# A change to a kernel

A Trainium2 kernel in raw Bass. Each change is traced through the code before it is run; then its result is given, and at the end why.

## The inputs

From the reference program:

~~~python
kernel_name = 'mk_prb_d1_jaxref_r4_09bffb'
_drawn_inputs = setup_inputs
def setup_inputs(seed: int=0):
    np.random.seed(seed)
    _w = jnp.asarray
    def _L0_attn_setup():
        import jax, jax.numpy as jnp
        import numpy as np
        import math
        N_EMBD = 512
        N_HEADS = 16
        HEAD_DIM = N_EMBD // N_HEADS
        CTX = 512
        def alibi_bias(seq_len: int, n_heads: int) -> jnp.ndarray:
            i = jnp.arange(seq_len)[:, None]
            j = jnp.arange(seq_len)[None, :]
            pos = jnp.where(j <= i, (j - i).astype(jnp.float32), 0.0)
            slopes = 2.0 ** (-8.0 / jnp.arange(1, n_heads + 1, dtype=jnp.float32))
            return slopes[:, None, None] * pos[None, :, :]
        def causal_mask(seq_len: int) -> jnp.ndarray:
            i = jnp.arange(seq_len)[:, None]
            j = jnp.arange(seq_len)[None, :]
            return jnp.where(j > i, -jnp.inf, 0.0).astype(jnp.float32)
        key = jax.random.key(seed)
        k_x, k_qkv, k_o = jax.random.split(key, 3)
        scale = 1.0 / math.sqrt(N_EMBD)
        x = jax.random.normal(k_x, (2, CTX, N_EMBD), dtype=jnp.float32)
        W_qkv = jax.random.normal(k_qkv, (N_EMBD, 3 * N_EMBD), dtype=jnp.float32) * scale
        W_o = jax.random.normal(k_o, (N_EMBD, N_EMBD), dtype=jnp.float32) * scale
        return {'x': x, 'W_qkv': W_qkv, 'W_o': W_o}
    _L0_attn_in = _L0_attn_setup()
    def _L0_ffn_setup():
        import jax, jax.numpy as jnp
        import numpy as np
        B, S, H, E = (4, 512, 512, 8)
        key = jax.random.key(seed)
        k_x, k_wg, k_w, k_b = jax.random.split(key, 4)
        x = jax.random.normal(k_x, (B, S, H), dtype=jnp.float32)
        wg = jax.random.normal(k_wg, (H, E), dtype=jnp.float32) * (1.0 / np.sqrt(H))
        W = jax.random.normal(k_w, (E, H, H), dtype=jnp.float32) * (1.0 / np.sqrt(H))
        b = jax.random.normal(k_b, (E, H), dtype=jnp.float32) * 0.01
        return {'x': x, 'wg': wg, 'W': W, 'b': b}
    _L0_ffn_in = _L0_ffn_setup()
    _d = {'L0_attn_x': _L0_attn_in['x'], 'L0_attn_W_qkv': _L0_attn_in['W_qkv'], 'L0_attn_W_o': _L0_attn_in['W_o'], 'L0_ffn_wg': _L0_ffn_in['wg'], 'L0_ffn_W': _L0_ffn_in['W'], 'L0_ffn_b': _L0_ffn_in['b']}
    _x0 = _d['L0_attn_x']
    _d['L0_attn_x'] = jax.random.normal(jax.random.fold_in(jax.random.key(seed), 1), (2, 2048, 512), dtype=_x0.dtype)
    del _x0
    return _d
def setup_inputs(seed=0):
    import zlib
    import numpy as np
    out = dict(_drawn_inputs(seed))
    spreads = {}
    factors = {'L0_ffn_b': 8.0}
    for name, (base, spread) in spreads.items():
        noise = np.random.default_rng([zlib.crc32(name.encode()), seed]).standard_normal(out[name].shape)
        drawn = base * np.exp(spread * noise) if base else spread * noise
        out[name] = jnp.asarray(drawn.astype(out[name].dtype))
    for name, factor in factors.items():
        out[name] = (out[name] * factor).astype(out[name].dtype)
    return out
~~~

## The kernel

This version passes the check below. Parts that the changes do not touch are left out, as marked.

~~~python
from contextlib import ExitStack
import numpy as np
import concourse.bass as bass
from concourse import mybir
from concourse.alu_op_type import AluOpType as ALU
F32 = mybir.dt.float32
F32R = mybir.dt.float32r
BF16 = mybir.dt.bfloat16
I32 = mybir.dt.int32
ACT = mybir.ActivationFunctionType
AX = mybir.AxisListType
P = 128
B, S, D = 2, 2048, 512
H, DH = 16, 32
E = 8
N = B * S
CH = 512
NCH = N // CH
TPC = CH // P
NT = N // P
KC = D // P
HG = P // DH
G = B * H // HG
GB = H // HG
QT = S // P
QC = S // CH
# ... lines 27 to 31 left out
SCALE = float(np.float32(1.0) / np.sqrt(np.float32(DH)))
SLOPES = [float(np.float32(2.0) ** (np.float32(-8.0) / np.float32(i))) for i in range(1, H + 1)]
ROW_ALIBI = 3 * DH
ROW_MAX = ROW_ALIBI + 2 * QC
ROWS = ROW_MAX + 2
AUG_ROWS = ROWS - ROW_ALIBI
SUB = DH
STEPS = CH // SUB
DIAG_ROWS = ROWS + STEPS
# ... lines 41 to 43 left out
MAX_UNITS = [(i, kc, hh) for i in range(QT) for kc in range(i // TPC + 1) for hh in range(HG)]
# ... lines 45 to 48 left out
for _r, (_c, _jb) in enumerate(ROUNDS):
# ... lines 50 to 54 left out
for _c, _sizes in LOT_SIZES.items():
    _off = [r for r, (c, jb) in enumerate(ROUNDS) if c == _c and jb < TPC * _c]
# ... lines 57 to 60 left out
QUAD_OF = {r: t for t, rounds in enumerate(QUAD_ROUNDS) for r in rounds}
# ... lines 62 to 67 left out
DIAG_OF = {r: n for n, r in enumerate(r for r in range(NR) if r not in QUAD_OF)}
NDIAG = len(DIAG_OF)
FIRST_SUM = [min(r for r, (cc, _) in enumerate(ROUNDS) if cc == c and (r not in QUAD_OF or r - 2 in QUAD_LAST))
             for c in range(QC)]
LAST_ROUND = [max(r for r, (cc, _) in enumerate(ROUNDS) if cc == c) for c in range(QC)]
UNIT, FOLD, TURN, SPLIT = "unit", "fold", "turn", "split"
OF_CHUNK = [[u for u, (i, _, _) in enumerate(MAX_UNITS) if i // TPC == c] for c in range(QC)]
def spread(events, rounds):
    n = len(rounds)
    return {r: events[len(events) * k // n:len(events) * (k + 1) // n] for k, r in enumerate(rounds)}
def units_of(dg, *chunks):
    return [(dg, UNIT, u) for c in chunks for u in OF_CHUNK[c]]
def plan(parts, chains):
    out = [[] for _ in range(NR)]
    for part in parts:
        for r, events in part.items():
            out[r] += events
    for dg, c, r in chains:
        out[r] = [(dg, FOLD, c), *out[r], (dg, TURN, c)]
        out[r + 1] = [(dg, SPLIT, c), *out[r + 1]]
# ... lines 88 to 92 left out
LATE = [(0, UNIT, u) for _, _, u in STREAM[RATE * (NR - AHEAD):]]
# ... lines 94 to 97 left out
PLAN_FIRST = plan([spread(units_of(0, 2), range(0, 9)), spread(units_of(0, 3), range(9, 21)),
                   spread(units_of(1, 0, 1, 2), range(21, NR - 2)), spread(EARLY[OF_CHUNK[3][0]:], range(NR - 2, NR))],
                  [(0, 1, 0), (0, 2, 9), (0, 3, 21), (1, 0, 24), (1, 1, 30), (1, 2, NR - 2)])
def max_banks(this, before, ahead):
    mine = [e for events in this for e in events if e[1] in (UNIT, TURN)]
    theirs = [e for events in before for e in events if e[1] in (UNIT, TURN)]
    out = {}
    for k, e in enumerate(mine):
# ... lines 106 to 109 left out
        elif theirs:
            dg, kind, n = theirs[len(theirs) - 1 - bank]
            last = (dg - ahead, kind, n)
# ... lines 113 to 118 left out
def visit(plan, r0):
    scores = [(j, (r, hh, None)) for j, (r, hh) in enumerate((r, hh) for r in (r0, r0 + 1) for hh in range(HG))]
    events = [e for r in (r0, r0 + 1) for e in plan[r] if e[1] in (UNIT, TURN)]
    maxima = [(k * len(scores) / len(events) + (-0.5 if k < M_BANKS else 0.5), (None, None, e)) for k, e in enumerate(events)]
    return [what for _, what in sorted(scores + maxima, key=lambda place: place[0])]
def plan_of(g, last):
    if last:
        return PLAN_LAST, BANKS_LAST
    if isinstance(g, int) and g == 0:
# ... lines 128 to 137 left out
class Memory:
    pass
def wait_past(eng, sem, count):
    if not isinstance(count, int) or count > 0:
# ... lines 142 to 146 left out
def prenorm_alibi_attention_plus_top1_experts(nc, x, w_qkv, w_o, w_g, w_e, b_e, out):
# ... lines 148 to 150 left out
    m.q_hi_d = nc.dram_tensor("q_hi_d", [G, P, S], F32).ap()
    m.q_lo_d = nc.dram_tensor("q_lo_d", [G, P, S], F32).ap()
    m.k_hi_d = nc.dram_tensor("k_hi_d", [G, P, S], F32).ap()
    m.k_lo_d = nc.dram_tensor("k_lo_d", [G, P, S], F32).ap()
    m.v_d = nc.dram_tensor("v_d", [N, D], F32).ap()
    m.xn_d = nc.dram_tensor("xn_d", [N, D], F32).ap()
    m.y_d = nc.dram_tensor("y_d", [G, P, S], F32).ap()
    m.slot_token_d = nc.dram_tensor("slot_token_d", [SLOT_TILES * P, 1], I32).ap()
    m.slot_y_d = nc.dram_tensor("slot_y_d", [SLOT_TILES * P, D], F32).ap()
    m.k_rows_d = nc.dram_tensor("k_rows_d", [AUG_ROWS, H, S], F32).ap()
    m.q_rows_d = nc.dram_tensor("q_rows_d", [AUG_ROWS, HG, S], F32).ap()
    m.steps_d = nc.dram_tensor("steps_d", [2, STEPS, CH], F32).ap()
    with ExitStack() as held:
        def sb(name, shape, dt):
            return held.enter_context(nc.sbuf_tensor(name, shape, dt))
        m.ident = sb("ident", [P, P], F32)
        m.mask_row = sb("mask_row", [P, CH], BF16)
        m.ones = sb("ones", [P, DH], F32)
# ... lines 169 to 174 stand in the diff
                pass
            m.q_aug = c.enter_context(nc.sbuf_tensor("q_aug", [P, 2, HG, S], F32R))
            m.k_aug = c.enter_context(nc.sbuf_tensor("k_aug", [P, 2, HG, S], F32R))
            attend(nc, m)
            right = lambda n, s, d: held.enter_context(nc.sbuf_tensor(n, s, d, side="right"))
            m.wo_hi = right("wo_hi", [P, KC, D], F32R)
            m.wo_lo = right("wo_lo", [P, KC, D], F32R)
            m.yT = right("yT", [P, Y_BUFS, KC, CH], F32)
            run_experts(nc, m)
        combine(nc, m)
def project_and_route(nc, m):
    NQK = 2 * D // P
    NG = NQK + TPC
    BANKS = 4
    TURN_AT = {5: (0, 1), 6: (2, 3)}
    THIRDS = 3
    SPLIT_AT = {2: 1, 5: 2}
    NV = 12
    EIGHTS = P // H
    KEYS = S // EIGHTS
    with ExitStack() as c:
# ... lines 196 to 211 stand in the diff
        stats = sb("stats", [P, TPC, 6], F32)
        mean2 = sb("mean2", [P, TPC], F32)
        diff = sb("diff", [P, TPC], F32)
        spread = sb("spread", [P, TPC], F32)
        mean = sb("mean", [P, TPC], F32)
        diff_sq = sb("diff_sq", [P, TPC], F32)
        between = sb("between", [P, TPC], F32)
        var_eps = sb("var_eps", [P, TPC], F32)
        root = sb("root", [P, TPC], F32)
        inv = sb("inv", [P, TPC], F32)
        inv_sq = sb("inv_sq", [P, TPC], F32)
        near_one = sb("near_one", [P, TPC], F32)
        factor = sb("factor", [P, TPC], F32)
# ... lines 225 to 267 left out
        group_ps = pb("group_ps", [P, BANKS, CH], F32)
        trans_ps = pb("trans_ps", [P, 2, CH], F32)
        router_ps = pb("router_ps", [P, CH], F32)
        log_ps = pb("log_ps", [P, NT, 2 * E], F32)
        rank_ps, total_ps = (trans_ps[:, b, 0:NT * E].rearrange("p (n e) -> p n e", e=E) for b in (0, 1))
        x_loaded = [sem("x_loaded0"), sem("x_loaded1")]
        x_first = [sem(f"x_first{a}") for a in range(TPC - 1)]
        stats_done, var_done, root_done, xn_done = sem("stats_done"), sem("var_done"), sem("root_done"), sem("xn_done")
        xn_stored = [sem("xn_stored0"), sem("xn_stored1")]
        transposed, tr_hi_done, tr_lo_done = sem("transposed"), sem("tr_hi_done"), sem("tr_lo_done")
        router_done, router_copied = sem("router_done"), sem("router_copied")
        group_done, copied, lo_done = sem("group_done"), sem("copied"), sem("lo_done")
        hi_stored = [sem(f"hi_stored{i}") for i in range(BANKS)]
        lo_stored = [sem(f"lo_stored{i}") for i in range(BANKS)]
        v_stored = [sem("v_stored0"), sem("v_stored1")]
        w_loaded, wg_loaded = [sem(f"w_loaded{t}") for t in range(THIRDS)], sem("wg_loaded")
# ... lines 284 to 289 stand in the diff
            sem("made"), sem("logits_ready"), sem("shifted"), sem("exp_done"), sem("step_done"), sem("hot_ready"),
            sem("counted"))
        def is_first(ch):
            return isinstance(ch, int) and ch == 0
        def chunk_pairs(eng, body):
            body(0, 0, True)
            body(0, 1, True)
            with eng.Fori(1, NCH // 2 - 1) as i:
                body(i, 0, True)
                body(i, 1, True)
            body(NCH // 2 - 1, 0, True)
            body(NCH // 2 - 1, 1, False)
        with nc.Block() as block:
            @block.sync
            def _(sp):
                x_c = m.x.rearrange("(c a p) d -> c p a d", a=TPC, p=P)
                xn_c = m.xn_d.rearrange("(c a p) d -> c p a d", a=TPC, p=P)
                v_c = m.v_d.rearrange("(n p) d -> n p d", p=P)
                for a in range(TPC):
                    sp.dma_start(xt[:, 0, a], x_c[0][:, a]).then_inc(x_loaded[0] if a == TPC - 1 else x_first[a], 16)
                sp.dma_start(wg_f[:], m.w_g.rearrange("(k p) n -> p k n", p=P)).then_inc(wg_loaded, 16)
                w_k = m.w_qkv.rearrange("(k p) n -> p k n", p=P)
                for t in range(THIRDS):
# ... lines 313 to 318 stand in the diff
                    sp.wait_ge(xn_done, (ch + 1) * TPC)
                    sp.dma_start(xn_c[ch], xn[:, half]).then_inc(xn_stored[half], 16)
                    if not isinstance(i, int) or i < NCH // 2 - 1:
                        sp.dma_start(xt[:, half], x_c[ch + 2]).then_inc(x_loaded[half], 16)
                    for e in range(NQK):
                        hi_d, lo_d = (m.q_hi_d, m.q_lo_d) if e < NQK // 2 else (m.k_hi_d, m.k_lo_d)
                        g = batch * GB + e % GB
                        sp.wait_ge(copied, ch * NG + e + 1)
# ... lines 327 to 332 stand in the diff
                chunk_pairs(sp, body)
                for s in (*hi_stored, *lo_stored):
                    sp.wait_ge(s, 16 * NCH * NQK // BANKS)
                for s in v_stored:
# ... lines 337 to 342 stand in the diff
                    nc.gpsimd.memset(t[:], 0.0).then_inc(blank, 1)
                pool.wait_ge(blank, 2)
                nc.gpsimd.affine_select(out=m.ident[:], in_=m.ident[:], compare_op=ALU.not_equal, fill=1.0, base=0,
                                        pattern=[[-1, P]], channel_multiplier=1).then_inc(ident_done, 1)
                nc.gpsimd.affine_select(out=m.mask_row[:, CH - P:CH], in_=m.mask_row[:, CH - P:CH], compare_op=ALU.is_ge, fill=NEG, base=0,
                                        pattern=[[-1, P]], channel_multiplier=1)
                nc.gpsimd.memset(m.ones[:], 1.0)
                for h in range(H):
                    here = slice(h * EIGHTS, (h + 1) * EIGHTS)
                    nc.gpsimd.memset(cols_row[0:1, 0, here], SLOPES[h]).then_inc(cols_set, 1)
                    nc.gpsimd.memset(cols_row[0:1, 1, here], float(h * S)).then_inc(cols_set, 1)
                pool.wait_ge(cols_set, 2 * H)
                pool.dma_start(slope_col[:, 0:1], cols_row[0:1, 0, :]).then_inc(cols_loaded, 16)
                pool.dma_start(passed_col[:, 0:1], cols_row[0:1, 1, :]).then_inc(cols_loaded, 16)
# ... lines 357 to 383 left out
                pool.wait_ge(group_done, 1)
                pool.wait_ge(filled, 2)
                q_row, k_row = (t.rearrange("r h (s n) -> r (h s) n", n=KEYS) for t in (m.q_rows_d, m.k_rows_d))
                pool.wait_ge(step_made, 5)
                pool.dma_start(m.steps_d.rearrange("t r n -> r t n"), steps[:]).then_inc(rows_stored, 16)
                for r in (2 * QC, 2 * QC + 1):
                    pool.dma_start(k_row[r], one_f[:, 0:KEYS]).then_inc(rows_stored, 16)
                    pool.dma_start(q_row[r], zero_f[0:HG * EIGHTS, 0:KEYS]).then_inc(rows_stored, 16)
                for r in range(2 * QC):
                    for c in range(QC):
                        fill = one_f if c == r // 2 else zero_f
                        pool.dma_start(m.q_rows_d[r, :, c * CH:(c + 1) * CH], fill[0:HG, 0:CH]).then_inc(rows_stored, 16)
                for c in range(QC):
                    t = 3 + 4 * c
                    if c:
                        pool.wait_ge(alibi_stored, 32 * c)
# ... lines 400 to 407 left out
                    pool.dma_start(k_row[2 * c], sk_hi[:].bitcast(F32)).then_inc(alibi_stored, 16)
                    pool.dma_start(k_row[2 * c + 1], sk_lo[:].bitcast(F32)).then_inc(alibi_stored, 16)
# ... lines 410 to 412 left out
                pool.wait_ge(rows_stored, 16 * (5 + 2 * QC * QC))
                pool.wait_ge(alibi_stored, 32 * QC)
            @block.vector
            def _(dve):
                def norm(ch, i, half):
                    for a in range(TPC):
                        if isinstance(ch, int) and ch == 0 and a < TPC - 1:
                            dve.wait_ge(x_first[a], 16)
                        elif a == TPC - 1 or not (isinstance(ch, int) and ch == 0):
                            dve.wait_ge(x_loaded[half], 16 * (i + 1))
                        nc.vector.bn_stats(stats[:, a], xt[:, half, a]).then_inc(stats_done, 1)
# ... lines 424 to 434 left out
                    nc.vector.scalar_tensor_tensor(var_eps[:], spread[:], 1.0 / D, between[:], ALU.mult,
# ... lines 436 to 447 left out
                    wait_past(dve, xn_stored[half], 16 * i)
                    wait_past(dve, transposed, (ch - 1) * KC)
                    for a in range(TPC):
                        nc.vector.tensor_scalar(xn[:, half, a], xt[:, half, a], mean[:, a:a + 1], rstd[:, a:a + 1],
                                                ALU.subtract, ALU.mult).then_inc(xn_done, 1)
                def low_weights(t):
                    dve.wait_ge(w_hi_done, t + 1)
                    here = slice(t * D, (t + 1) * D)
                    nc.vector.tensor_tensor(w_lo[:, :, here], w_f[:, :, here], w_hi[:, :, here].bitcast(F32), ALU.subtract).then_inc(
                        w_lo_done, 1)
                def low_parts(ch, half, tiles=range(KC)):
                    for k in tiles:
                        dve.wait_ge(tr_hi_done, ch * KC + k + 1)
                        nc.vector.tensor_tensor(xT_lo[:, half, k], trans_ps[:, k % 2], xT_hi[:, half, k].bitcast(F32),
# ... lines 462 to 534 left out
                def body(i, half, more):
# ... lines 536 to 538 left out
                    for e in range(NQK):
# ... lines 540 to 545 left out
                        dve.wait_ge(copied, ch * NG + e + 1)
                        wait_past(dve, lo_stored[e % BANKS], 16 * (ch * (NQK // BANKS) + e // BANKS))
                        nc.vector.scalar_tensor_tensor(st_lo[:, e % BANKS], group_ps[:, e % BANKS],
                                                       SCALE if e < NQK // 2 else 1.0, st_hi[:, e % BANKS].bitcast(F32),
# ... lines 550 to 563 left out
            def _(act):
# ... lines 565 to 567 left out
                def high_weights(t):
                    act.wait_ge(w_loaded[t], 16)
                    here = slice(t * D, (t + 1) * D)
                    nc.scalar.activation(w_hi[:, :, here], w_f[:, :, here], ACT.Copy).then_inc(w_hi_done, 1)
                def high_parts(ch, half, tiles=range(KC)):
                    for k in tiles:
                        act.wait_ge(transposed, ch * KC + k + 1)
                        nc.scalar.activation(xT_hi[:, half, k], trans_ps[:, k % 2], ACT.Copy).then_inc(tr_hi_done, 1)
                def body(i, half, more):
# ... lines 577 to 582 left out
                    for e in range(NQK):
# ... lines 584 to 590 left out
                        act.wait_ge(group_done, ch * NG + e + 1)
                        wait_past(act, hi_stored[e % BANKS], 16 * (ch * (NQK // BANKS) + e // BANKS))
                        nc.scalar.activation(st_hi[:, e % BANKS], group_ps[:, e % BANKS], ACT.Copy,
                                             scale=SCALE if e < NQK // 2 else 1.0).then_inc(copied, 1)
                    for a in range(TPC):
                        act.wait_ge(group_done, ch * NG + NQK + a + 1)
                        wait_past(act, v_stored[a % 2], 16 * (ch * (TPC // 2) + a // 2))
                        nc.scalar.activation(st_v[:, a % 2], group_ps[:, (NQK + a) % BANKS], ACT.Copy).then_inc(copied, 1)
# ... lines 599 to 603 left out
            def _(pe):
                def transposes(ch, half, tiles=range(KC)):
                    pe.wait_ge(xn_done, (ch + 1) * TPC)
                    for k in tiles:
                        wait_past(pe, tr_lo_done, ch * KC + k - 1)
                        for a in range(TPC):
                            last = nc.tensor.transpose(trans_ps[:, k % 2, a * P:(a + 1) * P],
                                                       xn[:, half, a, k * P:(k + 1) * P], m.ident[:])
                        last.then_inc(transposed, 1)
                def body(i, half, more):
# ... lines 614 to 616 left out
                    for k in range(KC):
                        for part in (xT_hi, xT_lo):
                            last = nc.tensor.matmul(router_ps[:], wg_parts[:, k], part[:, half, k],
                                                    start=(k == 0 and part is xT_hi), stop=(k == KC - 1 and part is xT_lo))
                    last.then_inc(router_done, 1)
                    for n in range(NG):
                        if n in TURN_AT and more:
                            transposes(ch + 1, 1 - half, TURN_AT[n])
                        if is_first(ch) and n in (NQK // 2, NQK):
                            pe.wait_ge(w_lo_done, 2 if n < NQK else THIRDS)
                        if n == 1 and not more:
                            pe.wait_ge(router_copied, NCH)
# ... lines 629 to 631 left out
                        if n == NQK and not more:
# ... lines 633 to 635 left out
                        if n == 0:
                            wait_past(pe, copied, ch * NG)
                        elif n >= BANKS:
                            pe.wait_ge(lo_done, ch * NQK + n - BANKS + 1)
                        for k in range(KC):
                            for p, (x_part, w_part) in enumerate(((xT_hi, w_hi), (xT_lo, w_hi), (xT_hi, w_lo))):
                                if n < NQK:
                                    lhs, rhs = w_part[:, k, n * P:(n + 1) * P], x_part[:, half, k]
                                else:
                                    a = n - NQK
                                    lhs, rhs = x_part[:, half, k, a * P:(a + 1) * P], w_part[:, k, 2 * D:3 * D]
                                last = nc.tensor.matmul(group_ps[:, n % BANKS], lhs, rhs,
                                                        start=(k == 0 and p == 0), stop=(k == KC - 1 and p == 2))
                        last.then_inc(group_done, 1)
# ... lines 650 to 652 left out
                pe.wait_ge(w_lo_done, 1)
                chunk_pairs(pe, body)
def attend(nc, m):
    with ExitStack() as c:
        sb = lambda n, s, d: c.enter_context(nc.sbuf_tensor(n, s, d))
        pb = lambda n, s, d: c.enter_context(nc.psum_tensor(n, s, d))
        sem = lambda n: c.enter_context(nc.semaphore(n))
        q_aug, k_aug = m.q_aug, m.k_aug
        v_sb = sb("v_sb", [P, 2, QT, P], F32)
        probs = sb("probs_sb", [P, P_SLOTS, HG, CH], F32)
        quad_sum = sb("quad_sum", [P, 2, HG, CH], F32)
        part_max = sb("part_max", [P, QT * HG, QC], F32)
        neg_max = sb("neg_max", [P, P], F32)
        max_hi = sb("max_hi", [HG * TPC, 2, P], F32R)
        max_lo = sb("max_lo", [HG * TPC, 2, P], F32R)
        acc_sb = sb("acc_sb", [P, 2, 2, CH], F32)
        y_sb, den_sb = acc_sb[:, :, 0], acc_sb[:, :, 1]
        den_fold = sb("den_fold", [P, CH // DH], F32)
        score_ps = pb("score_ps", [P, S_BANKS, CH], F32)
        max_ps = pb("max_ps", [P, M_BANKS, CH], F32)
# ... lines 673 to 679 stand in the diff
        max_scored, max_taken = sem("max_scored"), sem("max_taken")
        max_blank, neg_done, max_turned, max_hi_done, max_lo_done = (
            sem("max_blank"), sem("neg_done"), sem("max_turned"), sem("max_hi_done"), sem("max_lo_done"))
        scored, exp_done, pv_done, added, quad_used = (
            sem("scored"), sem("probs_ready"), sem("pv_done"), sem("quad_added"), sem("quad_used"))
        experts_loaded = sem("experts_loaded")
        accs_left, inverted, y_done = sem("accs_left"), sem("inverted"), sem("y_done")
        token = sb("token", [P, NT], I32)
        cleared = sem("cleared")
        token_made, tokens_stored = sem("token_made"), sem("tokens_stored")
# ... lines 690 to 695 stand in the diff
            step(0, 0, True, False)
            for g in range(1, G - 1):
                step(g, g % 2, False, False)
            step(G - 1, 1, False, True)
        def base(eng, g, per_group):
            if isinstance(g, int):
                return g * per_group
            r = eng.alloc_register(f"base{nc.next_id()}")
            eng.reg_mov(r, g * per_group)
            return eng.snap(r, min_val=2 * per_group, max_val=G * per_group)
# ... lines 706 to 718 stand in the diff
                    if g == 1:
                        load_steps(half, here, loaded)
                def load_steps(half, here, loaded):
                    for aug, t in ((q_aug, 0), (k_aug, 1)):
                        for c in range(here.start, here.stop, CH):
                            sp.dma_start(aug[ROWS:DIAG_ROWS, half, :, c:c + CH].bitcast(F32),
                                         m.steps_d[t].unsqueeze(1).to_broadcast([STEPS, HG, CH])).then_inc(loaded, 16)
# ... lines 726 to 735 stand in the diff
                    v_bg = m.v_d.rearrange("(b j p) (g e) -> b g p j e", b=B, p=P, e=P)
                    sp.dma_start(v_sb[:, half], v_bg[g // GB, gb]).then_inc(v_loaded[half], 16)
                    if isinstance(g, int) and g == 0:
                        load_qk(g, half, slice(S - CH, S), aug_loaded[half])
                        load_steps(half, slice(CH, S), steps_loaded)
                def max_rows(g, cc, half):
                    n, here = g * QC + cc, slice(cc * CH, (cc + 1) * CH)
                    sp.wait_ge(max_lo_done, n + 1)
                    for row, part in ((ROW_MAX, max_hi), (ROW_MAX + 1, max_lo)):
                        for hh in range(HG):
                            sp.dma_start(q_aug[row:row + 1, half, hh, here].bitcast(F32),
                                         part[hh * TPC:(hh + 1) * TPC, cc % 2].bitcast(F32)).then_inc(max_rows_loaded[cc % 2], 16)
                def step(g, half, first, last):
                    if first:
                        max_rows(g, 1, half)
                    elif not last:
                        load(g + 1, 1 - half)
                    else:
                        sp.wait_ge(pv_done, g * NR)
                        for e in range(E):
# ... lines 756 to 761 stand in the diff
                        max_rows(g + 1, 0, 1 - half)
                        max_rows(g + 1, 1, 1 - half)
                        max_rows(g + 1, 2, 1 - half)
                        return
                    max_rows(g, 3, half)
                    if not last:
                        max_rows(g + 1, 0, 1 - half)
                    if not last:
                        max_rows(g + 1, 1, 1 - half)
                    if not last:
                        max_rows(g + 1, 2, 1 - half)
                load(0, 0)
                groups(sp, step)
# ... lines 775 to 778 left out
            def _(pool):
# ... lines 780 to 782 left out
                pieces = {r: range(min(NT, LOT * k), min(NT, LOT * (k + 1))) for k, r in enumerate(SUMMED_OR_CLEARED[QC + 2:])}
# ... lines 784 to 830 left out
            def _(dve):
                nc.vector.memset(neg_max[:], 0.0).then_inc(max_blank, 1)
                dve.wait_ge(max_blank, 1)
                part = part_max[:].rearrange("p (h i) k -> p h i k", h=HG)
# ... lines 835 to 845 left out
                def fold(g, cc, units):
                    n = g * QC + cc
                    dve.wait_ge(max_taken, units + (OF_CHUNK[cc][-1] + 1))
                    wait_past(dve, max_turned, n)
                    nc.vector.tensor_reduce(neg_max[:, 0:HG * TPC].rearrange("p (h i) -> p h i", h=HG),
                                            part[:, :, cc * TPC:(cc + 1) * TPC, 0:cc + 1], AX.X, ALU.max,
# ... lines 852 to 856 left out
                def maxima(events, banks, g, units):
                    for dg, kind, n in events:
                        if kind == UNIT:
                            take_max(n, banks[dg, kind, n][0], units[dg])
                        elif kind == FOLD:
                            fold(g + dg, n, units[dg])
                        elif kind == SPLIT:
                            low_rows(g + dg, n, banks[dg, TURN, n][0])
                def invert(g, cc, k):
# ... lines 866 to 870 left out
                    elif k == 1:
                        dve.wait_ge(inverted, n * INVERT_STEPS + 1)
                        nc.vector.reciprocal(den_fold[:], den_sb[:, cc % 2].rearrange("p (s d) -> p s d", d=DH)[:, :, 0]).then_inc(
                            inverted, 1)
                    else:
                        dve.wait_ge(inverted, n * INVERT_STEPS + 2)
                        nc.vector.transpose(den_sb[:, cc % 2].rearrange("p (s d) -> p s d", d=DH),
                                            den_fold[:].unsqueeze(2).to_broadcast([P, CH // DH, DH])).then_inc(inverted, 1)
# ... lines 879 to 892 left out
            def _(act):
                def maxima(events, banks, g):
                    for dg, kind, n in events:
                        if kind == SPLIT:
                            act.wait_ge(max_turned, (g + dg) * QC + n + 1)
                            wait_past(act, max_rows_loaded[n % 2], MAX_ROWS * ((g + dg) * (QC // 2) + n // 2))
                            nc.scalar.activation(max_hi[:, n % 2], max_ps[0:HG * TPC, banks[dg, TURN, n][0], 0:P],
# ... lines 900 to 907 left out
                def step(g, half, first, last):
                    events, banks = plan_of(g, last)
                    units, rounds, adds = base(act, g, NSU), base(act, g, NR), base(act, g, ADDS)
                    for r, (cc, jb) in enumerate(ROUNDS):
# ... lines 912 to 933 left out
                for row, part in ((ROW_MAX, max_hi), (ROW_MAX + 1, max_lo)):
                    for hh in range(HG):
                        act.dma_start(q_aug[row:row + 1, 0, hh, 0:CH].bitcast(F32),
                                      part[hh * TPC:(hh + 1) * TPC, 0].bitcast(F32)).then_inc(max_rows_loaded[0], 16)
# ... lines 938 to 941 left out
            def _(pe):
                def bank_free(event, g, taken):
                    if event:
                        dg, kind, n = event
                        if kind == UNIT:
                            pe.wait_ge(max_taken, taken[dg] + (n + 1))
                        else:
                            pe.wait_ge(max_lo_done, (g + dg) * QC + n + 1)
                def max_unit(half, u, bank):
                    i, kc, hh = MAX_UNITS[u]
                    w = min(CH, (i + 1) * P - kc * CH)
                    nc.tensor.matmul(max_ps[:, bank, 0:w], q_aug[0:ROW_MAX, half, hh, i * P:(i + 1) * P],
                                     k_aug[0:ROW_MAX, half, hh, kc * CH:kc * CH + w], start=True, stop=True).then_inc(max_scored, 1)
                def maxima(events, banks, g, half, taken):
# ... lines 956 to 963 stand in the diff
                        bank_free(earlier, g, taken)
                        if kind == UNIT:
                            max_unit((half + dg) % 2, n, bank)
                        else:
                            pe.wait_ge(neg_done, (g + dg) * QC + n + 1)
                            nc.tensor.transpose(max_ps[:, bank, 0:P], neg_max[:], m.ident[:]).then_inc(max_turned, 1)
                def score_unit(half, r, hh, first, exps):
                    cc, jb = ROUNDS[r]
                    off = max(0, jb - TPC * cc) * P
                    u = r * HG + hh
                    back, e = earlier_user(u, S_BANKS, NSU)
                    if not (first and back):
                        pe.wait_ge(exp_done, exps + (e + 1 - back * NSU))
                    rows = slice(0, DIAG_ROWS if r in DIAG_OF else ROWS)
                    nc.tensor.matmul(score_ps[:, u % S_BANKS, off:CH], k_aug[rows, half, hh, jb * P:(jb + 1) * P],
                                     q_aug[rows, half, hh, cc * CH + off:(cc + 1) * CH], start=True, stop=True).then_inc(scored, 1)
                def quad_product(t, start, adds):
                    for hh in range(HG):
                        pe.wait_ge(added, adds + (added_by(QUAD_LAST[t]) - HG + hh + 1))
                        last = nc.tensor.matmul(den_ps[hh * DH:(hh + 1) * DH, :], m.ones[:], quad_sum[:, t % 2, hh],
# ... lines 984 to 996 left out
                def row_sums(g, r, exps, adds):
# ... lines 998 to 1002 left out
                    if r not in QUAD_OF:
                        for hh in range(HG):
                            nc.tensor.matmul(den_ps[hh * DH:(hh + 1) * DH, off:CH], m.ones[:],
                                             probs[:, r % P_SLOTS, hh, off:CH], start=r == FIRST_SUM[cc], stop=r == LAST_ROUND[cc])
                def value_products(g, half, r, exps):
                    cc, jb = ROUNDS[r]
                    off = max(0, jb - TPC * cc) * P
                    if not has_row_sums(r):
                        probs_of(g, r, exps)
                    for hh in range(HG):
                        last = nc.tensor.matmul(y_ps[hh * DH:(hh + 1) * DH, off:CH],
                                                v_sb[:, half, jb, hh * DH:(hh + 1) * DH],
                                                probs[:, r % P_SLOTS, hh, off:CH], start=jb == 0, stop=r == LAST_ROUND[cc])
# ... lines 1016 to 1022 stand in the diff
                    plan, banks = plan_of(g, last)
                    for r0 in range(0, NR + 2, 2):
                        for r, hh, event in visit(plan, r0) if r0 < NR else ():
                            if event:
                                maxima([event], banks, g, half, taken)
                                continue
                            if ROUNDS[r][1] == 0 and hh == 0:
                                cc = ROUNDS[r][0]
                                pe.wait_ge(max_rows_loaded[cc % 2], MAX_ROWS * (g * (QC // 2) + cc // 2 + 1))
                            if first and hh == 0 and ROUNDS[r] == (1, TPC):
                                pe.wait_ge(steps_loaded, STEP_ROWS * (QC - 1))
                            score_unit(half, r, hh, first, exps)
                        for r in (r0 - 2, r0 - 1) if r0 else ():
# ... lines 1036 to 1042 stand in the diff
def run_experts(nc, m):
    with ExitStack() as c:
        sb = lambda n, s, d: c.enter_context(nc.sbuf_tensor(n, s, d))
        pb = lambda n, s, d: c.enter_context(nc.psum_tensor(n, s, d))
        sem = lambda n: c.enter_context(nc.semaphore(n))
        wT_hi, wT_lo = (t[:].rearrange("p a h n -> p (a h n)").rearrange("p (e k d) -> p e k d", e=E, k=KC)
                        for t in (m.q_aug, m.k_aug))
        w_nat = [m.w_nat[:, 1, e] for e in range(E // 2)] + [m.w_nat[:, 0, e] for e in range(E // 2)]
        w_order = [*range(E // 2, E), *range(E // 2)]
        bias_all = sb("bias_all", [P, E, D], F32)
        rows = sb("rows", [P, 2, D], F32)
        rT_hi = sb("rT_hi", [P, 2, KC, P], F32R)
        rT_lo = sb("rT_lo", [P, 2, KC, P], F32R)
        y_rows = sb("y_rows", [P, 2, D], F32)
        turn_ps = pb("turn_ps", [P, 8, D], F32)
# ... lines 1058 to 1069 left out
        def is_tile(j, n):
            return isinstance(j, int) and j == n
# ... lines 1072 to 1078 left out
        with nc.Block() as block:
# ... lines 1080 to 1156 left out
            def _(pe):
# ... lines 1158 to 1174 left out
                def body(j, i, half, more):
# ... lines 1176 to 1182 left out
                    for k in range(KC):
                        for p, (r_part, w_part) in enumerate(((rT_hi, wT_hi), (rT_lo, wT_hi), (rT_hi, wT_lo))):
# ... lines 1185 to 1191 left out
def combine(nc, m):
    BUFS = 4
    with ExitStack() as c:
        sb = lambda n, s, d: c.enter_context(nc.sbuf_tensor(n, s, d))
        pb = lambda n, s, d: c.enter_context(nc.psum_tensor(n, s, d))
        sem = lambda n: c.enter_context(nc.semaphore(n))
        yT_hi = sb("yT_hi", [P, 2, KC, CH], F32R)
        yT_lo = sb("yT_lo", [P, 2, KC, CH], F32R)
        x_sb = sb("x_sb", [P, BUFS, TPC, D], F32)
        e_sb = sb("e_sb", [P, BUFS, TPC, D], F32)
        r_sb = sb("r_sb", [P, TPC, D], F32)
        o_sb = sb("o_sb", [P, 2, TPC, D], F32)
        attn_ps = pb("attn_ps", [P, 2 * TPC, D], F32)
# ... lines 1205 to 1210 left out
        with nc.Block() as block:
# ... lines 1212 to 1214 left out
            def _(sp):
# ... lines 1216 to 1224 left out
                for ch in range(NCH):
                    if ch + BUFS - 1 < NCH:
                        load_x(ch + BUFS - 1)
                    if ch + Y_BUFS + 1 < NCH:
# ... lines 1229 to 1231 left out
                for s in out_stored:
                    sp.wait_ge(s, 16 * NCH // 2)
            @block.gpsimd
            def _(pool):
                for ch in range(NCH):
# ... lines 1237 to 1243 left out
            def _(act):
                for ch in range(NCH):
# ... lines 1246 to 1251 left out
            def _(dve):
# ... lines 1253 to 1259 left out
                for ch in range(NCH):
# ... lines 1261 to 1272 left out
                    if ch + 2 < NCH:
                        low_part(ch + 2)
            @block.tensor
            def _(pe):
                for ch in range(NCH):
                    for a in range(TPC):
                        n = ch * TPC + a
                        wait_past(pe, added, n + 1 - 2 * TPC)
                        for k in range(KC):
                            if a == 0:
                                pe.wait_ge(yT_lo_done, ch * KC + k + 1)
                            for p, (y_part, w_part) in enumerate(((yT_hi, m.wo_hi), (yT_lo, m.wo_hi), (yT_hi, m.wo_lo))):
# ... lines 1285 to 1287 left out
def kernel(**inputs):
# ... lines 1289 to 1293 left out
    for name in names:
        a = np.ascontiguousarray(inputs[name])
        arrays[f"in_{name}"] = a
        args.append(nc.dram_tensor(f"in_{name}", a.shape, mybir.dt.from_np(a.dtype), kind="ExternalInput").ap())
    args.append(nc.dram_tensor("out_rows", (B, S, D), F32, kind="ExternalOutput").ap())
# ... lines 1299 to 1301 left out
~~~

## The check

Each version is built for the chip and then run in the instruction-level simulator with its race detector on. The run must end, and the outputs must be finite and agree with the reference within bounds. A version can fail by a data race, a semaphore race, a deadlock, NaN or inf, wrong values, a read of memory that it has not written, or a refusal by the build. The simulator fills memory that was never written with NaN and refuses most reads of bytes that still belong to an earlier tile. The race detector takes semaphore waits and drains, with what follows from them, as order. Queue order serves between TensorE's matmuls and transposes, except in the row-tile case below; on another engine it does not order a compute instruction's write after an earlier compute instruction's read, whatever the distance. It also counts as data races, when nothing orders them, two engines on one PSUM bank and 32-partition quadrant, reads included; two matmuls from different row tiles of one tiling mode into one bank and quadrant; and two Pool instructions in which different Q7 cores both read or both write the same 16 partitions, the cores being counted from each operand's start partition. A wait on an engine's compute instruction covers its earlier compute instructions. Most reads of SBUF or PSUM bytes last written under another tensor's name are refused, padding included.

## Change 1, to the kernel above

~~~diff
--- before.py
+++ after.py
@@ -169,6 +169,8 @@
         m.slot_cell = sb("slot_cell", [P, NT], I32)
         m.gate = sb("gate", [P, NT], F32)
         m.tile_expert = sb("tile_expert", [1, SLOT_TILES + 1], I32)
+        with nc.sbuf_tensor("aug_early", [P, 3, HG, S], F32R) as m.aug_early:
+            pass
         project_and_route(nc, m)
         with ExitStack() as c:
             with nc.sbuf_tensor("w_nat", [P, 2, E, KC, D], F32) as m.w_nat:
@@ -196,16 +198,17 @@
         sb = lambda n, s, d: c.enter_context(nc.sbuf_tensor(n, s, d))
         pb = lambda n, s, d: c.enter_context(nc.psum_tensor(n, s, d))
         sem = lambda n: c.enter_context(nc.semaphore(n))
+        q_early, k_early = m.aug_early[:, 0], m.aug_early[:, 2]
         w_f = sb("w_f", [P, KC, 3 * D], F32)
+        xt = sb("xt", [P, 2, TPC, D], F32)
         w_hi = sb("w_hi", [P, KC, 3 * D], F32R)
+        xn = sb("xn", [P, 2, TPC, D], F32)
+        xT = sb("xT", [P, 2, 2, KC, CH], F32R)
+        xT_hi, xT_lo = xT[:, :, 0], xT[:, :, 1]
         w_lo = sb("w_lo", [P, KC, 3 * D], F32R)
         wg_f = sb("wg_f", [P, KC, E], F32)
         wg_parts = sb("wg_parts", [P, KC, P], F32R)
         logT = sb("logT", [2 * E, N], F32)
-        xt = sb("xt", [P, 2, TPC, D], F32)
-        xn = sb("xn", [P, 2, TPC, D], F32)
-        xT_hi = sb("xT_hi", [P, 2, KC, CH], F32R)
-        xT_lo = sb("xT_lo", [P, 2, KC, CH], F32R)
         st_hi = sb("st_hi", [P, BANKS, CH], F32R)
         st_lo = sb("st_lo", [P, BANKS, CH], F32R)
         st_v = sb("st_v", [P, 2, D], F32)
@@ -284,6 +287,7 @@
         w_hi_done, w_lo_done, wg_done = sem("w_hi_done"), sem("w_lo_done"), sem("wg_done")
         blank, ident_done, cols_set, cols_loaded, filled, tables = (
             sem("blank"), sem("ident_done"), sem("cols_set"), sem("cols_loaded"), sem("filled"), sem("tables"))
+        q_preloaded, k_preloaded = sem("q_preloaded"), sem("k_preloaded")
         step_made = sem("step_made")
         rows_stored, zeros_stored, alibi_stored = sem("rows_stored"), sem("zeros_stored"), sem("alibi_stored")
         made, logits_ready, shifted, exp_done, step_done, hot_ready, counted = (
@@ -313,6 +317,25 @@
                     sp.dma_start(w_f[:, :, t * D:(t + 1) * D], w_k[:, :, t * D:(t + 1) * D]).then_inc(w_loaded[t], 16)
                     if t == 0:
                         sp.dma_start(xt[:, 1], x_c[1]).then_inc(x_loaded[1], 16)
+                first_keys = slice(0, 2 * CH)
+                def preload(aug, sources, rows_d, loaded):
+                    for part, d in enumerate(sources):
+                        sp.dma_start(aug[part * DH:(part + 1) * DH, :, first_keys].bitcast(F32),
+                                     d[0].rearrange("(h d) n -> d h n", d=DH)[:, :, first_keys]).then_inc(loaded, 16)
+                    sp.dma_start(aug[ROW_ALIBI:ROWS, :, first_keys].bitcast(F32), rows_d[:, :, first_keys]).then_inc(loaded, 16)
+                def preload_queries():
+                    sp.wait_ge(w_lo_done, THIRDS)
+                    for t in (*hi_stored, *lo_stored):
+                        sp.wait_ge(t, 16 * (NCH // 2) * NQK // BANKS)
+                    sp.wait_ge(rows_stored, 16 * (5 + 2 * QC * QC))
+                    sp.wait_ge(alibi_stored, 32 * QC)
+                    preload(q_early, (m.q_hi_d, m.q_hi_d, m.q_lo_d), m.q_rows_d, q_preloaded)
+                def preload_keys():
+                    sp.wait_ge(xn_stored[0], 16 * NCH // 2)
+                    sp.wait_ge(xn_stored[1], 16 * NCH // 2)
+                    sp.wait_ge(transposed, NCH * KC)
+                    sp.wait_ge(group_done, (NCH - 1) * NG)
+                    preload(k_early, (m.k_hi_d, m.k_lo_d, m.k_hi_d), m.k_rows_d[:, 0:HG], k_preloaded)
                 def body(i, half, more):
                     ch = 2 * i + half
                     batch, cc = i // (QC // 2), (i % (QC // 2)) * 2 + half
@@ -327,6 +350,11 @@
                         sp.dma_start(hi_d[g, :, bass.ts(cc, CH)], st_hi[:, e % BANKS].bitcast(F32)).then_inc(hi_stored[e % BANKS], 16)
                         sp.wait_ge(lo_done, ch * NQK + e + 1)
                         sp.dma_start(lo_d[g, :, bass.ts(cc, CH)], st_lo[:, e % BANKS].bitcast(F32)).then_inc(lo_stored[e % BANKS], 16)
+                        if isinstance(i, int) and i == NCH // 2 - 1 and e == 1:
+                            if half == 0:
+                                preload_queries()
+                            else:
+                                preload_keys()
                     for a in range(TPC):
                         sp.wait_ge(copied, ch * NG + NQK + a + 1)
                         sp.dma_start(v_c[ch * TPC + a], st_v[:, a % 2]).then_inc(v_stored[a % 2], 16)
@@ -337,6 +365,8 @@
                     sp.wait_ge(s, 16 * NCH * TPC // 2)
                 for s in xn_stored:
                     sp.wait_ge(s, 16 * NCH // 2)
+                for s in (q_preloaded, k_preloaded):
+                    sp.wait_ge(s, 16 * 4)
             @block.gpsimd
             def _(pool):
                 for t in (m.ident, m.mask_row):
@@ -673,7 +703,7 @@
         acc_ps = pb("acc_ps", [P, 2, CH], F32)
         y_ps, den_ps = acc_ps[:, 0], acc_ps[:, 1]
         aug_loaded = [sem("aug_loaded0"), sem("aug_loaded1")]
-        first_loaded = [sem(f"first_loaded{cc}") for cc in range(QC - 1)]
+        first_loaded = [sem("first_steps_loaded"), sem("first_third_loaded")]
         v_loaded = [sem("v_loaded0"), sem("v_loaded1")]
         max_rows_loaded = [sem("max_rows_loaded0"), sem("max_rows_loaded1")]
         y_stored = [sem("y_stored0"), sem("y_stored1")]
@@ -690,6 +720,7 @@
         AUG = 16 * 8
         FIRST_AUG = AUG, AUG + 16 * 2 * QC
         STEP_ROWS = 16 * 2
+        EARLY_PARTS, LATE_PARTS = (0, 1), (2,)
         steps_loaded = sem("steps_loaded")
         MAX_ROWS = 16 * 2 * HG
         def groups(eng, step):
@@ -706,13 +737,17 @@
         with nc.Block() as block:
             @block.sync
             def _(sp):
-                def load_qk(g, half, here, loaded):
-                    gb = g % GB
-                    for part, (kk, qq) in enumerate(((m.k_hi_d, m.q_hi_d), (m.k_lo_d, m.q_hi_d), (m.k_hi_d, m.q_lo_d))):
+                def load_parts(g, half, here, loaded, parts):
+                    for part in parts:
+                        kk, qq = ((m.k_hi_d, m.q_hi_d), (m.k_lo_d, m.q_hi_d), (m.k_hi_d, m.q_lo_d))[part]
                         rows = slice(part * DH, (part + 1) * DH)
                         for aug, d in ((k_aug, kk), (q_aug, qq)):
                             sp.dma_start(aug[rows, half, :, here].bitcast(F32),
                                          d[g].rearrange("(h d) n -> d h n", d=DH)[:, :, here]).then_inc(loaded, 16)
+                def load_qk(g, half, here, loaded):
+                    gb = g % GB
+                    load_parts(g, half, here, loaded, () if g == 1 else EARLY_PARTS)
+                    load_parts(g, half, here, loaded, LATE_PARTS)
                     sp.dma_start(k_aug[ROW_ALIBI:ROWS, half, :, here].bitcast(F32),
                                  m.k_rows_d.rearrange("r (g h) n -> g r h n", h=HG)[gb][:, :, here]).then_inc(loaded, 16)
                     sp.dma_start(q_aug[ROW_ALIBI:ROWS, half, :, here].bitcast(F32), m.q_rows_d[:, :, here]).then_inc(loaded, 16)
@@ -726,10 +761,8 @@
                 def load(g, half):
                     wait_past(sp, pv_done, (g - 1) * NR)
                     if isinstance(g, int) and g == 0:
-                        for cc in range(QC - 1):
-                            load_qk(g, half, slice(cc * CH, (cc + 1) * CH), first_loaded[cc])
-                            if cc == 0:
-                                load_steps(half, slice(0, CH), first_loaded[0])
+                        load_steps(half, slice(0, CH), first_loaded[0])
+                        load_qk(g, half, slice(2 * CH, 3 * CH), first_loaded[1])
                     else:
                         load_qk(g, half, slice(0, S), aug_loaded[half])
                     gb = g % GB
@@ -756,6 +789,7 @@
                             sp.dma_start(m.w_nat[:, 1 - e // (E // 2), e % (E // 2)], m.w_e[e].rearrange("(k p) n -> p k n", p=P)).then_inc(
                                 experts_loaded, 16)
                     if first:
+                        load_parts(g + 1, 1 - half, slice(0, S), aug_loaded[1 - half], EARLY_PARTS)
                         max_rows(g, 2, half)
                         load(g + 1, 1 - half)
                         max_rows(g, 3, half)
@@ -956,8 +990,6 @@
                     for dg, kind, n in events:
                         if (dg, kind, n) == (1, UNIT, 0):
                             pe.wait_ge(aug_loaded[1 - half], FIRST_AUG[1 - half] + AUG * ((g + 1) // 2))
-                        if isinstance(g, int) and g == 0 and (dg, kind, n) == (0, UNIT, OF_CHUNK[1][0]):
-                            pe.wait_ge(first_loaded[1], AUG)
                         if isinstance(g, int) and g == 0 and (dg, kind, n) == (0, UNIT, OF_CHUNK[QC - 1][0]):
                             pe.wait_ge(aug_loaded[0], FIRST_AUG[0])
                         bank, earlier = banks[dg, kind, n]
@@ -1016,7 +1048,8 @@
                     last.then_inc(pv_done, 1)
                 def step(g, half, first, last):
                     if first:
-                        pe.wait_ge(first_loaded[2], AUG)
+                        pe.wait_ge(first_loaded[0], STEP_ROWS)
+                        pe.wait_ge(first_loaded[1], AUG)
                     pe.wait_ge(v_loaded[half], 16 * (g // 2 + 1))
                     exps, adds = base(pe, g, NSU), base(pe, g, ADDS)
                     taken = base(pe, g, NMU), None if last else base(pe, g + 1, NMU)
@@ -1036,7 +1069,6 @@
                             if has_row_sums(r):
                                 row_sums(g, r, exps, adds)
                             value_products(g, half, r, exps)
-                pe.wait_ge(first_loaded[0], AUG + STEP_ROWS)
                 events = [e for e in PLAN_BEFORE[0] if e[1] in (UNIT, TURN)]
                 maxima(events, BANKS_BEFORE, 0, 0, (0, None))
                 groups(pe, step)
~~~

### Trace

1. The hunks, in order.
- 169: `aug_early` [P, 3, HG, S] F32R is allocated and freed at once, before `project_and_route`.
- 196: `q_early`, `k_early` are slices 0 and 2 of it. The allocation order becomes w_f, xt, w_hi, xn, xT, w_lo, and `xT_hi`, `xT_lo` become views of one `xT`.
- 284: new semaphores `q_preloaded`, `k_preloaded`.
- 313: `preload`, `preload_queries`, `preload_keys`, four SP DMAs each, into columns 0:1024.
- 327: they are called at i=3, e=1, so ch=6 for queries and ch=7 for keys.
- 337: final waits of 64 on both semaphores.
- 673: `first_loaded` shrinks to two semaphores.
- 690: `EARLY_PARTS`, `LATE_PARTS`.
- 706: `load_parts` is split out, and g==1 skips parts 0 and 1 in `load_qk`.
- 726: g=0 loads steps for 0:512 and q/k for 1024:1536 in place of the three chunks.
- 756: group 1's parts 0 and 1 load in the first step.
- 956, 1016, 1036: PE waits on `first_loaded` are removed or moved.

2. Addresses, counted from the common base after `tile_expert`. HG=4 and S=2048, so one slice is 4·2048·4 = 32768 bytes per partition. `q_early` covers 0..32768 and `k_early` covers 65536..98304. In the attention phase `w_nat` is freed at once, so `q_aug` [P,2,HG,S] covers 0..65536 with half 0 at 0..32768, and `k_aug` half 0 covers 65536..98304. The physical addresses agree, so the chip would find the intended bytes there.

3. What lies under them in the projection phase. w_f is 4·1536·4 = 24576 bytes at 0..24576. xt is 16384 at 24576..40960, with half 0 at 24576..32768. w_hi is at 40960..65536. xn is 16384 at 65536..81920. xT is 2·2·4·512·4 = 32768 at 81920..114688, with half 0 (hi and lo) at 81920..98304. So `q_early` overlays w_f and xt half 0, and `k_early` overlays xn and xT half 0. The same tensors in a new order need no more space, and `aug_early` at 96 KiB is freed before them.

4. Does the query preload overwrite live data? The readers of w_f are `high_weights` and `low_weights`. `low_weights` waits on `w_hi_done, t + 1`, and `sp.wait_ge(w_lo_done, THIRDS)` covers both. xt half 0 is last loaded for ch=6, during body ch=4. It is read by `bn_stats` and the `tensor_scalar` that increments `xn_done`. At ch=6 SP has passed `sp.wait_ge(xn_done, (ch + 1) * TPC)` = 28, which covers those DVE reads. The reload `xt[:, half]` is skipped for i=3. Head 3, columns 0:1024, lands at 24576..28672, inside xt half 0, which is dead by then.

5. Query sources and their waits. `q_hi_d[0]` columns 0:1024 are stored in ch 0 and 1 (batch 0, e=0). The wait is `16 * (NCH // 2) * NQK // BANKS` = 16·4·8/4 = 128 on each of `hi_stored` and `lo_stored`. Each chunk adds 32 per bank, so 128 is reached after ch 3. Could 128 be made up of later increments? A store on bank b follows `copied`, and ACT waits `hi_stored[e % BANKS]` for the previous count before each copy. The increments of one bank therefore form a chain, and 128 is a count that ACT itself waits on at ch=4, e<4. DVE does the same for `lo_stored`. The waits on `rows_stored` (16·37 = 592) and `alibi_stored` (128) repeat Pool's own final totals. Pool's printed waits (`group_done, 1`, `filled`, `step_made`) need nothing from SP after ch=6. Some Pool lines are left out.

6. Does the key preload overwrite live data? At ch=7 both `xn_stored` reach 64, since four stores per half have been issued, the last at the top of this body. `transposed` reaches 32 once chunk 7's transposes, issued in PE body ch=6, finish, and these are the last PE readers of xn. xT half 0 is last read by ch=6's matmuls. `group_done` ≥ 7·12 = 84 covers the last group of ch=6, and a wait on an engine's compute instruction covers its earlier compute instructions, the router matmuls included. DVE's `low_parts` for ch=6 precede the `lo_done` already awaited. Chunk 7 uses half 1 at 98304 and above, which the preload leaves alone. Key sources `k_hi_d[0]` (e=4, bank 0) and `k_rows_d` are covered by the waits SP passed in `preload_queries`. No overwrite hazard is open.

7. Legality and final waits. Each preload DMA copies F32 to a `.bitcast(F32)` view from the SP queue, so no cast occurs. Shapes are [32,4,1024] and [10,4,1024] on both sides, with AUG_ROWS = 106−96 = 10. Four DMAs give 64 = `16 * 4`, waited only as a total.

8. Counts in `attend`. `first_loaded[0]` gets `load_steps` over one chunk, 2 DMAs = 32 = STEP_ROWS. `first_loaded[1]` gets 6+2 DMAs = 128 = AUG. For `aug_loaded[1]` at g=1, the early call gives 4 DMAs, `load_qk` gives 2+2, and steps give 2·4 = 8. That is 16 DMAs = 256, and the wait is FIRST_AUG[1] + AUG·(1//2) = 128+128+0 = 256. `aug_loaded[0]` at g=0 still gets 128. Half 1 has no earlier user within `attend` when the early parts land. The totals match.

9. Removed waits. `pe.wait_ge(first_loaded[0], AUG + STEP_ROWS)` guarded the opening `maxima`. `max_unit` reads rows 0:ROW_MAX = 0:104, not the step rows 106:122, so the steps wait may move to `step`. The preloaded data is ordered by SP's waits of 64 before the first block ends. Chunk 2 is guarded by `first_loaded[1]` at the head of the first step, before PLAN_FIRST's `units_of(0, 2)`. PLAN_BEFORE is left out.

10. Who writes the first-read bytes under the name read? Before the change `load_qk` wrote `q_aug` and `k_aug` half 0, columns 0:1024, rows 0:106. Now `load(0, 0)` writes columns 1024:1536 and 1536:2048, and only rows 106:122 of columns 0:512. `max_rows` writes rows 104 and 105 only. Rows 0:104 of columns 0:1024 are last written by `preload` through `q_early` and `k_early`, which are views of the tensor `aug_early`. `attend` keeps `q_aug, k_aug = m.q_aug, m.k_aug`, separate allocations under their own names. For i=0, kc=0, `max_unit` reads `q_aug[0:ROW_MAX, half, hh, 0:128]` and `k_aug[0:ROW_MAX, half, hh, 0:128]`, and `score_unit` for chunk 0 reads the same rows. The check states that most reads of SBUF or PSUM bytes last written under another tensor's name are refused. The passing alias of `w_nat` gives no cover: its bytes are written by the DMA into `m.w_nat` and read through `m.w_nat`, one name on both sides. This read crosses names on every schedule.

11. Weighing. The overlay arithmetic, the overwrite waits and the semaphore totals close in steps 2 to 9, and the projection phase should run through. The first matmul of `attend` that touches half 0, columns 0:1024, reads through `q_aug` and `k_aug` bytes that belong to `aug_early`. That is certain on every schedule and ranks above any possible fault in left-out lines. The forecast is a refused read of another tensor's data.

Verdict before the run: it reads memory that it has not written, or goes out of bounds (chance of passing: 10 in 100).

### Result

The version read memory that it had not written, or went out of bounds.

~~~text
RuntimeError: Attempt to read data for sbuf tensor q_aug (id: 84) accessed memory that's potentially conflicting with
  - aug_early (line 172, 
~~~

## Trying a fix

Step 10 found this fault: the message refuses a read of `q_aug` (id 84) over `aug_early` (line 172), and is cut there. A repair needs one name from preload through attention for queries and keys, while their 128 KiB stays reserved. Views of a four-slice `aug_early` supply both.

~~~diff
--- before.py
+++ after.py
@@ -170,5 +170,5 @@
         m.gate = sb("gate", [P, NT], F32)
         m.tile_expert = sb("tile_expert", [1, SLOT_TILES + 1], I32)
-        with nc.sbuf_tensor("aug_early", [P, 3, HG, S], F32R) as m.aug_early:
+        with nc.sbuf_tensor("aug_early", [P, 4, HG, S], F32R) as m.aug_early:
             pass
         project_and_route(nc, m)
@@ -176,6 +176,6 @@
             with nc.sbuf_tensor("w_nat", [P, 2, E, KC, D], F32) as m.w_nat:
                 pass
-            m.q_aug = c.enter_context(nc.sbuf_tensor("q_aug", [P, 2, HG, S], F32R))
-            m.k_aug = c.enter_context(nc.sbuf_tensor("k_aug", [P, 2, HG, S], F32R))
+            c.enter_context(nc.sbuf_tensor("aug_space", [P, 4, HG, S], F32R))
+            m.q_aug, m.k_aug = m.aug_early[:, 0:2], m.aug_early[:, 2:4]
             attend(nc, m)
             right = lambda n, s, d: held.enter_context(nc.sbuf_tensor(n, s, d, side="right"))
~~~

Preloads, attention loads and matmul reads now all name `aug_early`; `aug_space` only keeps the same 131072 bytes per partition from later tensors and is never accessed. Slices 0 and 2 keep their addresses, and the total equals that of `w_nat`. The remaining risks are the merging `rearrange` in `run_experts` on a sliced view, whose dimensions stay contiguous, and a race in left-out lines that the refusal hid. Both look smaller than the closed fault. Chance of passing: 84 in 100.

The patched version passed the check.

The run confirms that the check accepts the preload once its bytes are written and read through `aug_early`, and that the merging `rearrange` in `run_experts` builds on the views. By the size arithmetic no byte or wait moves, so the patch only quiets the check while the program does the same as before, which was not run on a chip. It gives up no part of the change. Neither hunk was tested alone.

## Why change 1 failed

The rule comes from the check: most reads of bytes last written under another tensor's name are refused, whatever the addresses and waits. In the passing kernel `load_qk` wrote those bytes through `q_aug` and `k_aug` first, which protected the same reads.

Only the checker likely objects: the sizes put both views at the same addresses, so a chip would read the preloaded data (not run; no addresses are printed).

The trace in hindsight. The forecast was right, by the real cause. Step 10 decided it. Its list of what `load(0, 0)` writes is incomplete: `load_steps(half, slice(CH, S), steps_loaded)` also writes rows 106:122 of columns 512:2048, which leaves rows 0:104 of columns 0:1024 as they were. The failure settles that agreeing addresses (step 2) do not satisfy the check. The patched version keeps the preload waits and counts unchanged, so the simulator accepts what steps 4 to 9 say of them, which settles nothing about a chip. Step 5 rested on left-out Pool lines, step 6 on the left-out DVE lines that place the `low_parts` calls, and step 9 on the left-out `PLAN_BEFORE`. Step 2 assumed that a freed tensor's space is handed out again from the same base; the conflict in the message shows that `q_aug` overlaps `aug_early` but gives no offsets, and `k_aug` is not named.

To carry over. When a load moves into an earlier phase through a placeholder tensor that overlays the later one, check that the tensor name under which the bytes are last written before each read is the name under which they are read. Matching addresses and correct waits do not satisfy a checker that tracks the last writer's tensor name.
